# A change to a kernel

A Trainium2 kernel in raw Bass. Each change is traced through the code before it is run; then its result is given, and at the end why.

## The inputs

From the reference program:

~~~python
kernel_name = 'mk_seq_postln_d2_jaxref_r8_558f04'
~~~

The reference program's inputs, by name, type and shape:

~~~text
L0_attn_hidden_states: float32 [4, 512, 512]
L0_attn_Wq: float32 [512, 512]
L0_attn_Wk: float32 [128, 512]
L0_attn_Wv: float32 [128, 512]
L0_attn_Wo: float32 [512, 512]
L0_ffn_gate_qweight: int32 [64, 1376]
L0_ffn_gate_scales: float16 [4, 1376]
L0_ffn_gate_zeros: int32 [4, 172]
L0_ffn_up_qweight: int32 [64, 1376]
L0_ffn_up_scales: float16 [4, 1376]
L0_ffn_up_zeros: int32 [4, 172]
L0_ffn_down_qweight: int32 [172, 512]
L0_ffn_down_scales: float16 [11, 512]
L0_ffn_down_zeros: int32 [11, 64]
L1_attn_w_down: float32 [128, 512]
L1_attn_b_down: float32 [128]
L1_attn_w_up: float32 [512, 128]
L1_attn_b_up: float32 [512]
L1_attn_gate1: float32 []
L1_attn_hy_in_w: float32 [552, 128]
L1_attn_hy_conv_w: float32 [288, 1, 7]
L1_attn_hy_conv_b: float32 [288]
L1_attn_hy_dt_bias: float32 [4]
L1_attn_hy_A_log: float32 [4]
L1_attn_hy_D: float32 [4]
L1_attn_hy_fcD_w: float32 [4, 256]
L1_attn_hy_norm_w: float32 [256]
L1_attn_hy_out_w: float32 [128, 256]
L1_ffn_gate_w: int32 [512, 1792]
L1_ffn_gate_z: int32 [4, 1792]
L1_ffn_gate_s: float32 [4, 1792]
L1_ffn_up_w: int32 [512, 1792]
L1_ffn_up_z: int32 [4, 1792]
L1_ffn_up_s: float32 [4, 1792]
L1_ffn_down_w: int32 [1792, 512]
L1_ffn_down_z: int32 [14, 512]
L1_ffn_down_s: float32 [14, 512]
~~~

## The kernel

This version passes the check below. Parts that the changes do not touch are left out, as marked.

~~~python
from contextlib import ExitStack
import numpy as np
import concourse.bass as bass
from concourse import mybir
F32 = mybir.dt.float32
F16 = mybir.dt.float16
BF16 = mybir.dt.bfloat16
I32 = mybir.dt.int32
ACT = mybir.ActivationFunctionType
ALU = mybir.AluOpType
AX = mybir.AxisListType.X
P = 128
NB, S, D = 4, 512, 512
NI = S // P
NT = NB * NI
KD = D // P
NH, NKV, HD = 32, 8, 16
NREP = NH // NKV
QKV = (NH + 2 * NKV) * HD
QK = (NH + NKV) * HD
VW = 34
W_SCALE = 256.0
INTER0, INTER1 = 1376, 1792
PACK = 8
DM, DIN, DST, NHY = 128, 256, 16, 4
CONV = DIN + 2 * DST
PROJ = 2 * DIN + 2 * DST + 2 * NHY
MASKED = -1e30
EPS = 1e-5
def bcast(ap, axis, n):
    shape = list(ap.shape)
    shape.insert(axis, n)
    return ap.unsqueeze(axis).broadcast_to(shape)
class Own:
    def __init__(self, eng, sem):
        self.eng, self.sem, self.base, self.n = eng, sem, 0, 0
    def did(self, ins):
        ins.then_inc(self.sem, 1)
        self.n += 1
        return self.base + self.n
    def wait(self, mark):
        self.eng.wait_ge(self.sem, mark)
    def link(self, ins):
        self.wait(self.did(ins))
    def enter(self, i, per):
        self.start, self.per = self.base + self.n, per
        self.base, self.n = self.start + i * per, 0
    def leave(self, times):
        assert self.n == self.per, f"steps of the loop's body: {self.n}, not {self.per}"
        self.base, self.n = self.start + times * self.per, 0
class Ffn:
    def __init__(self, inter):
        self.inter = inter
        self.tiles = [(f * P, min(P, inter - f * P)) for f in range(-(-inter // P))]
        self.n = len(self.tiles)
def units_of_batch():
    out = []
    for i in range(NI):
        w = (i + 1) * P
        g = 512 // w
        out += [(i, w, h, g) for h in range(0, NH, g)]
    return out
NLD1 = 14
DVE_LOOP = 109
POOL_LOOP = 48
DVE_LOOP1 = 183
UNITS = units_of_batch()
NU = len(UNITS)
OG = 8
NOG = NH // OG
LAST = {i: max(n for n, u in enumerate(UNITS) if u[0] == i) for i in range(NI)}
OG_END = {}
# ... lines 73 to 76 left out
NGU = 2 * F0.n
H2 = S // 2
G_AT = {1 + 2 * n * 4 // 3: n for n in range(NGU)}
U_AT = {1 + (2 * n + 1) * 4 // 3: n for n in range(NGU)}
OUT6 = [(LAST[i] + 7, LAST[i] + 11) for i in range(NI)]
G_SLOT = {n: u for u, n in G_AT.items()}
GU_BANK = {}
for _u, _n in sorted(G_AT.items()):
    _busy = any(lo - 2 <= _u <= hi for lo, hi in OUT6)
    GU_BANK[_n] = 7 if _busy or GU_BANK.get(_n - 1) == 6 else 6
GU_PREV = {n: max([m for m in range(n) if GU_BANK[m] == GU_BANK[n]], default=None) for n in range(NGU)}
DOWN0 = max(U_AT) + 3
DP = 5
DOWN_AT = {DOWN0 + (DP + 1) * i + k: (i, k) for i in range(NI) for k in range(DP)}
Y_AT = {DOWN0 + (DP + 1) * i + DP: i for i in range(NI)}
FTR_AT = {DOWN0 + 8 + 5 * i: i for i in range(NI - 1)}
UEND = NU + 17
W1C = 448
CHG = [(k, c) for k in "gu" for c in range(0, INTER1, W1C)]
ND1 = 4
NC1R = len(CHG) + ND1
W1_AT = {6 + 7 * c: c for c in range(NC1R)}
HW = INTER0 // 2
CH0 = [(k, g, c, HW) for k in "gu" for g in range(KD) for c in (0, HW)] + [("d", g, 0, D) for g in range(F0.n)]
CH0_AT = {1 + 3 * c: c for c in range(len(CH0))}
F1 = Ffn(INTER1)
NG1 = 2 * F1.n
PASS_AT = (0, 16)
MIX = 32
HEAD = MIX + 6
GU1 = [0] + [PASS_AT[0] + k for k in range(1, 14)] + [15] + [PASS_AT[1] + k for k in range(1, 14)]
GU1_AT = {u: n for n, u in enumerate(GU1)}
# ... lines 109 to 114 left out
def build(nc, A):
    ctx = ExitStack()
    sems = {}
    def sem(name):
        if name not in sems:
            sems[name] = ctx.enter_context(nc.semaphore(name))
        return sems[name]
    def allocator(stack):
        return lambda name, shape, dt=F32: stack.enter_context(nc.sbuf_tensor(name, shape, dt))
    f0, f1 = Ffn(INTER0), Ffn(INTER1)
    with ctx:
        sb = allocator(ctx)
        ps = ctx.enter_context(nc.psum_tensor("ps", [P, 8, 512], F32))
        identf = sb("identf", [P, P])
        identh = sb("identh", [P, P], F16)
        identb = sb("identb", [P, P], BF16)
        mask = sb("mask", [P, P], BF16)
        neghalf = sb("neghalf", [P, 4])
        L = ExitStack()
# ... lines 134 to 138 left out
        wqkv = lb("wqkv", [P, KD, QKV])
        wo = lb("wo", [P, KD, D])
        xin = lb("xin", [P, NI, D])
        V = lb("V", [P, NI, NKV, VW], F16)
# ... lines 143 to 160 left out
        LI = ExitStack()
# ... lines 162 to 164 left out
        xT = lb("xT", [P, 2, KD, P])
# ... lines 166 to 170 left out
        LS = ExitStack()
# ... lines 172 to 183 left out
        y16 = lb("y16", [P, 2, D], F16)
# ... lines 185 to 193 left out
        C = ExitStack()
# ... lines 195 to 203 left out
        x2a = cb("x2a", [P, NB, D])
        CX = ExitStack()
# ... lines 206 to 227 left out
        CB = cb("CB", [P, 16])
        Rf = cb("Rf", [P, 3, 3, NHY])
        Sb = cb("Sb", [P, 3, 3, NHY])
        M = cb("M", [P, NB, NB, NHY])
# ... lines 232 to 247 left out
        rstdd = cb("rstdd", [P, 2])
        C.close()
        zs_dram = {k: nc.dram_tensor(f"zs_{k}", [16, INTER0], F16, kind="Internal").ap() for k in "gud"}
        x2_dram = nc.dram_tensor("x2_dram", [NT, P, D], F32, kind="Internal").ap()
        w1_dram = {k: [nc.dram_tensor(f"w1_{k}{p}", [KD, P, INTER1] if k in "gu" else [f1.n, P, D], F16, kind="Internal").ap() for p in "hl"]
                   for k in "gud"}
        w1_rows = {k: A[f"q1{k}"].rearrange("(g p) n -> g p n", p=P) for k in "gud"}
        x2_blocks = x2_dram.rearrange("(l i) p d -> i p l d", l=NB)
        out_tiles = A["out"].rearrange("b (i p) d -> b i p d", p=P)
        x_rows = A["x"].rearrange("b (i p) d -> b p i d", p=P)
        block = ctx.enter_context(nc.Block())
        def w1_chunk(f, c):
            last = isinstance(f, int) and f == NB - 1
            if c < len(CHG):
                k, c0 = CHG[c]
                return k, 0 if last else f + 1, slice(c0, c0 + W1C), W1C
            return "d", ND1 * f + c - len(CHG), slice(0, D), D
        def one(ap, g, cols):
            return ap[bass.ds(g, 1), :, cols].rearrange("o p n -> (o p) n")
        NC1L = len(CHG) + f1.n - ND1 * (NB - 1)
        NC1 = NC1R * (NB - 1) + NC1L
        def gu_bank(b, n):
            return GU_BANK[n] if b is not None else 6 + n % 2
        def down_bank(b, i):
            return 7 if b is not None else 6 + i % 2
        def rows0(k, g):
            return min(P, INTER0 - g * P) if k == "d" else P
        t1 = yy[:, :, :].rearrange("p a b -> p (a b)")[:, 0:3 * CONV].rearrange("p (l c) -> p l c", l=3)
        t2 = ty[:, :, :].rearrange("p a b -> p (a b)")[:, 0:2 * CONV].rearrange("p (l c) -> p l c", l=2)
# ... lines 277 to 281 left out
        def xs_b(m):
            return bcast(xc[:, m, 0:DIN].rearrange("p (h c) -> p h c", h=NHY), 1, NB)
        def m_b(m):
            return bcast(M[:, :, m, :], 3, DIN // NHY)
        def w1_load(sp, c, k, g, cols, n):
            sp.wait_ge(sem("w1_lo"), c)
            sp.sem_inc(sem("sp_seen"), 1)
            sp.dma_start(vq[:, 0:n].bitcast(I32), one(w1_rows[k], g, cols)).then_inc(sem("ld_w1c"), 16)
            sp.dma_start(vz[:, 0:n], A[f"z1{k}"][bass.ds(g, 1), cols].rearrange("o n -> (o n)").partition_broadcast(P)).then_inc(sem("ld_w1c"), 16)
            sp.dma_start(vs[:, 0:n], A[f"s1{k}"][bass.ds(g, 1), cols].rearrange("o n -> (o n)").partition_broadcast(P)).then_inc(sem("ld_w1c"), 16)
        def w1_store(sp, c, k, g, cols, n):
            sp.wait_ge(sem("w1_lo"), c + 1)
            sp.sem_inc(sem("sp_seen"), 1)
            sp.dma_start(one(w1_dram[k][0], g, cols), vh[:, 0:n]).then_inc(sem("st_w1"), 16)
            sp.dma_start(one(w1_dram[k][1], g, cols), vl[:, 0:n]).then_inc(sem("st_w1"), 16)
        def sp_round(sp, f, last=False):
            n = NC1L if last else NC1R
            for c in range(n + 1):
                if c < n:
                    w1_load(sp, NC1R * f + c, *w1_chunk(f, c))
                if c:
                    w1_store(sp, NC1R * f + c - 1, *w1_chunk(f, c - 1))
        def load_x(sp, b):
            sp.wait_ge(sem("x1_sum"), NI * b)
            sp.sem_inc(sem("sp_seen"), 1)
            sp.dma_start(xin[:, :, :], x_rows[bass.ds(b, 1)].rearrange("o p i d -> (o p) i d")).then_inc(sem("ld_x"), 16)
        @block.sync
        def _(sp):
            sp.dma_start(xin[:, :, :], x_rows[0]).then_inc(sem("ld_x"), 16)
            for name, t in (("wqkvT", wqkv), ("woT", wo)):
                sp.dma_start(t[:, :, :], A[name].rearrange("(k p) n -> p k n", p=P)).then_inc(sem("ld_wa"), 16)
            sp.dma_start(costab[:, :, :], A["cos"].rearrange("(i p) n -> p i n", p=P)).then_inc(sem("ld_wa"), 16)
            sp.dma_start(sintab[:, :, :], A["sin"].rearrange("(i p) n -> p i n", p=P)).then_inc(sem("ld_wa"), 16)
            sp.dma_start(shift[:, :], A["shift"]).then_inc(sem("ld_shift"), 16)
            for n, k in enumerate("gud"):
                G, N8 = (KD, INTER0 // PACK) if k in "gu" else (f0.n, D // PACK)
                if n:
                    sp.wait_ge(sem("zk_done"), n)
# ... lines 320 to 323 left out
                r = rows0(k, g)
                mi = "gud".index(k)
                sp.wait_ge(sem("st_zs"), 16 * (mi + 1))
                if c >= 2:
                    sp.wait_ge(sem("deq_d"), c - 1)
                src = bcast(A[f"q0{k}"][g * 16:g * 16 + r // PACK, c0:c0 + n], 1, PACK)
                sp.dma_start(pk[0:r, c % 2, 0:n], src).then_inc(sem(f"ld_pk{c % 2}"), 16)
                sp.dma_start(zb[0:r, c % 2, 0:n], zs_dram[k][g, c0:c0 + n].partition_broadcast(r)).then_inc(sem(f"ld_pk{c % 2}"), 16)
                sp.dma_start(w0[k][1][0:r, g, c0:c0 + n], A[f"s0{k}"][g, c0:c0 + n].partition_broadcast(r)).then_inc(sem(f"ld_pk{c % 2}"), 16)
            load_x(sp, 1)
            sp.wait_ge(sem("w0_ready"), 1)
            with sp.Fori(0, NB - 2) as f:
                sp_round(sp, f)
                load_x(sp, f + 2)
            sp_round(sp, NB - 2)
            sp_round(sp, NB - 1, last=True)
            sp.wait_ge(sem("loop_act"), 1)
            sp.wait_ge(sem("loop_dve"), 1)
            sp.wait_ge(sem("loop_pe"), 1)
            sp.wait_ge(sem("loop_pool"), 1)
            sp.wait_ge(sem("st_x2"), 16 * NT)
            sp.dma_start(x2a[:, :, :], x2_blocks[0]).then_inc(sem("ld_x2"), 16)
            sp.dma_start(wdT[:, :, :], A["wdT"].rearrange("(k p) n -> p k n", p=P)).then_inc(sem("ld_wd"), 16)
# ... lines 347 to 368 left out
            def results(f):
                for l in range(NB):
                    sp.wait_ge(sem("out_ready"), NB * f + l + 1)
                    sp.sem_inc(sem("sp_seen"), 1)
                    sp.dma_start(out_tiles[l, bass.ds(f, 1)].rearrange("o p d -> (o p) d"), x3r[:, l, :]).then_inc(sem("st_out"), 16)
            def load_x2(s):
                sp.wait_ge(sem("x3_sum"), NB * s)
                sp.sem_inc(sem("sp_seen"), 1)
                sp.dma_start(x2a[:, :, :], x2_blocks[bass.ds(s, 1)].rearrange("o p l d -> (o p) l d")).then_inc(sem("ld_x2"), 16)
            load_x2(1)
            with sp.Fori(0, NI - 2) as f:
# ... lines 380 to 384 left out
        def w1_prep(pool, own, c, n):
            pool.wait_ge(sem("ld_w1c"), 48 * (c + 1))
            q, z, hi, lo = (t[:, 0:n] for t in (vq, vz, vh, vl))
            own.link(pool.tensor_tensor(q.bitcast(I32), q.bitcast(I32), z, ALU.subtract))
            pool.sem_inc(sem("w1_i"), 1)
            own.link(pool.tensor_scalar(q, q.bitcast(I32), W_SCALE, 0.0, ALU.mult, ALU.add))
            own.link(pool.tensor_tensor(q, q, vs[:, 0:n], ALU.mult))
            pool.sem_inc(sem("w1_i"), 1)
            pool.wait_ge(sem("st_w1"), 32 * c)
            pool.sem_inc(sem("w1_i"), 1)
            own.link(pool.tensor_scalar(hi, q, 1.0, 0.0, ALU.mult, ALU.add))
            pool.tensor_tensor(lo, q, hi, ALU.subtract).then_inc(sem("w1_lo"), 1)
        def round_pool(pool, own, b, f):
# ... lines 398 to 402 left out
            for u in range(UEND):
# ... lines 404 to 421 left out
                if f is not None:
# ... lines 423 to 428 left out
                    if u - 1 in Y_AT:
# ... lines 430 to 432 left out
                        pool.wait_ge(sem("x2_done"), NI * f + i + 1)
                        pool.dma_start(x2_dram[bass.ds(NI * f + i, 1)].rearrange("o p d -> (o p) d"), x1r[:, i, :]).then_inc(sem("st_x2"), 16)
        def round1_pool(pool, s, f):
            def ffn(u):
                if f is not None:
                    if u - 2 in GU1_AT:
                        n = GU1_AT[u - 2]
                        j, half = divmod(n, 2)
                        cols = slice(half * H2, half * H2 + H2)
                        pool.wait_ge(sem("f1_hi"), NG1 * f + n + 1)
                        pool.tensor_tensor(int1[1][:, j, cols], prod1[:, n % 2, :], int1[0][:, j, cols], ALU.subtract).then_inc(sem("f1_lo"), 1)
                    if u in OUT1_AT:
                        i = OUT1_AT[u]
                        pool.wait_ge(sem("ve4"), NB * f + i + 1)
                        pool.tensor_tensor(rstdd[:, i % 2:i % 2 + 1], ved[:, i % 2:i % 2 + 1], neghalf[:, 0:1], ALU.pow).then_inc(sem("rstd4"), 1)
# ... lines 448 to 475 left out
        def layer1_pool(pool):
            pool.wait_ge(sem("loop_act"), 1)
            pool.wait_ge(sem("loop_dve"), 1)
            pool.wait_ge(sem("loop_pe"), 1)
            round1_pool(pool, 0, None)
            with pool.Fori(0, NI - 1) as f:
                round1_pool(pool, f + 1, f)
            round1_pool(pool, None, NI - 1)
        @block.gpsimd
        def _(pool):
            own = Own(pool, sem("own_pool"))
            own.did(pool.memset(identf[:, :], 0.0))
            own.did(pool.memset(identh[:, :], 0.0))
            own.did(pool.memset(identb[:, :], 0.0))
            own.link(pool.memset(mask[:, :], 0.0))
            for t in (identf, identh, identb):
                own.did(pool.affine_select(out=t[:, :], in_=t[:, :], compare_op=ALU.not_equal, fill=1.0, base=0,
                                           pattern=[[-1, P]], channel_multiplier=1))
            own.did(pool.affine_select(out=mask[:, :], in_=mask[:, :], compare_op=ALU.is_ge, fill=MASKED, base=0,
                                       pattern=[[-1, P]], channel_multiplier=1))
            own.did(pool.memset(neghalf[:, :], -0.5))
            own.did(pool.memset(V[:, :, :, 2 * HD + 1:VW], 0.0))
            own.did(pool.memset(stk[:, :, :, :, :, :], 0.0))
            own.link(pool.memset(V[:, :, :, 2 * HD:2 * HD + 1], 1.0))
            pool.sem_inc(sem("consts"), 1)
            round_pool(pool, own, 0, None)
            with pool.Fori(0, NB - 1) as f:
                own.enter(f, POOL_LOOP)
                round_pool(pool, own, f + 1, f)
                own.leave(NB - 1)
            round_pool(pool, own, None, NB - 1)
            pool.sem_inc(sem("loop_pool"), 1)
            layer1_pool(pool)
        def stage_act(act, b, i):
            act.wait_ge(sem("qk"), NI * b + i + 1)
            if i:
                act.wait_ge(sem("str"), 4 * NI * b + 4 * i)
            q = qk[:, i % 2, 0:NH * HD].rearrange("p (h c) -> p h c", h=NH)
            k = qk[:, i % 2, NH * HD:QK].rearrange("p (h c) -> p h c", h=NKV)
            act.activation(stq[:, :, 0:4:2, :], bcast(q, 2, 2), ACT.Copy, scale=HD ** -0.5)
            act.activation(stk[:, :, 0, 0, 0:2, :], bcast(k, 2, 2), ACT.Copy)
            act.activation(stk[:, :, 1, 1, 0:2, :], bcast(k, 2, 2), ACT.Copy)
            vp = ps[:, 1 + 2 * (i % 2), QK - 512:QKV - 512].rearrange("p (g c) -> p g c", g=NKV)
            act.activation(V[:, i, :, 0:HD], vp, ACT.Copy).then_inc(sem("st_hi"), 1)
            for gi in (0, 2):
                act.wait_ge(sem("str"), 4 * NI * b + 4 * i + gi + 1)
                dst = (qT if gi < 2 else kT)[:, 0:8, i * P:(i + 1) * P]
                act.activation(dst, ps[:, 4, :].bitcast(F16).rearrange("p (a n) -> p a n", a=8), ACT.Copy).then_inc(sem("ste_act"), 1)
        def projections_act(act, b):
            for i in range(NI):
                act.wait_ge(sem("xtr"), NI * b + i + 1)
                if i >= 2:
                    act.wait_ge(sem("proj"), NI * b + i - 1)
                act.activation(xT[:, i % 2, :, :].rearrange("p k n -> p (k n)"), ps[:, 6 + i % 2, :], ACT.Copy).then_inc(sem("xte"), 1)
                if i >= 1:
                    stage_act(act, b, i - 1)
            stage_act(act, b, NI - 1)
        def ffn0_input_act(act, b, i):
            act.wait_ge(sem("ftr"), NI * b + i + 1)
            act.activation(xh[:, :, i * P:(i + 1) * P], ps[:, 6, :].rearrange("p (k n) -> p k n", k=KD), ACT.Copy).then_inc(sem("fxh"), 1)
        def round_act(act, b, f):
            if b is not None:
                projections_act(act, b)
            for u in range(UEND):
                if f is not None and u - 1 in U_AT:
                    n = U_AT[u - 1]
                    r = f0.tiles[n // 2][1]
                    act.wait_ge(sem("f0_gu"), NGU * f + n + 1)
                    if n >= 2:
                        act.wait_ge(sem("f0_prod"), NGU * f + n - 1)
                    act.activation(sg[0:r, n % 2, :], ps[0:r, gu_bank(b, n), 0:H2], ACT.Tanh, scale=0.5 / W_SCALE).then_inc(sem("f0_sg"), 1)
                if b is not None:
                    if 2 <= u <= NU + 1:
                        v = u - 2
                        i, w, h0, g = UNITS[v]
                        act.wait_ge(sem("ptr"), NU * b + v + 1)
                        if v >= 3:
                            act.wait_ge(sem("pv"), NU * b + v - 2)
                        act.activation(pth[:, v % 3, 0:g * w], ps[:, 2 + v % 2, 0:g * w], ACT.Copy).then_inc(sem("pth"), 1)
                    if u < NU:
                        i, w, h0, g = UNITS[u]
                        act.wait_ge(sem("nmax"), NU * b + u + 1)
                        if u >= 2:
                            act.wait_ge(sem("ptr"), NU * b + u - 1)
                        for x in range(g):
                            ins = act.activation(Pe[:, u % 2, x * w:(x + 1) * w], ps[:, u % 2, x * w:(x + 1) * w], ACT.Exp,
                                                 bias=nmax[:, u % 4, x:x + 1])
                        ins.then_inc(sem("exp"), 1)
                    for i in range(NI):
                        if u == LAST[i] + 8:
                            act.wait_ge(sem("atr"), NI * b + i + 1)
                            act.activation(aT[:, :, :].rearrange("p k n -> p (k n)"), ps[:, 6, :], ACT.Copy).then_inc(sem("ate"), 1)
                    if u - 1 in FTR_AT:
                        ffn0_input_act(act, b, FTR_AT[u - 1])
                if f is not None:
                    if u - 3 in U_AT:
                        n = U_AT[u - 3]
                        j, half = divmod(n, 2)
                        r = f0.tiles[j][1]
                        act.wait_ge(sem("f0_prod"), NGU * f + n + 1)
                        act.activation(int0[0][0:r, j, half * H2:half * H2 + H2], prod[0:r, n % 2, :], ACT.Copy).then_inc(sem("f0_hi"), 1)
                    if u in Y_AT:
                        i = Y_AT[u]
                        act.wait_ge(sem("f0_down"), NI * f + i + 1)
                        if i >= 2:
                            act.wait_ge(sem("x2_sum"), NI * f + i - 1)
                        act.activation(y16[:, i % 2, :], ps[:, down_bank(b, i), :], ACT.Copy, scale=1.0 / W_SCALE).then_inc(sem("y16"), 1)
            if b is not None:
                ffn0_input_act(act, b, NI - 1)
        def ssm_input_act(act, q):
            act.wait_ge(sem("h_in"), q + 1)
            act.activation(xraw[:, :, 0:DIN], ps[:, 2:2 + NB, DIN:2 * DIN], ACT.Copy)
            bc = ps[:, 7, 0:NB * 64].rearrange("p (l c) -> p l c", l=NB)
            act.activation(xraw[:, :, DIN:CONV], bc[:, :, 0:2 * DST], ACT.Copy)
            act.activation(dtr[:, :, :], bc[:, :, 2 * DST:2 * DST + 2 * NHY], ACT.Copy).then_inc(sem("h_raw"), 1)
            act.activation(zg[:, :, :], ps[:, 2:2 + NB, 0:DIN], ACT.Silu).then_inc(sem("h_z"), 1)
        def adapter_input_act(act, s, at):
            if at == 0:
                for l in range(NB):
                    act.wait_ge(sem("c1_tr"), NB * s + l + 1)
                    act.activation(xTb[:, :, l * P:(l + 1) * P], ps[:, 2 + l, :].rearrange("p (k n) -> p k n", k=KD), ACT.Copy).then_inc(sem("c1_te"), 1)
            if at == 1:
                act.wait_ge(sem("c1_dn"), s + 1)
                act.activation(xmid[:, :], ps[:, 6, :], ACT.Gelu, bias=bdn[:, 0:1]).then_inc(sem("xmid"), 1)
            if at == 2:
                ssm_input_act(act, 2 * s)
        def round1_act(act, s, f, more):
            for u in range(UEND1):
                if f is not None:
# ... lines 605 to 610 left out
                    if u - 2 in GU1_AT:
                        n = GU1_AT[u - 2]
                        j, half = divmod(n, 2)
                        act.wait_ge(sem("f1_prod"), NG1 * f + n + 1)
                        act.activation(int1[0][:, j, half * H2:half * H2 + H2], prod1[:, n % 2, :], ACT.Copy).then_inc(sem("f1_hi"), 1)
                if s is not None:
                    if more:
                        adapter_input_act(act, s + 1, u - HEAD)
                    for p in range(2):
# ... lines 620 to 636 left out
                        if at == 14:
                            act.wait_ge(sem("h_ytr"), q + 1)
                            act.activation(yT[:, :, :], ps[:, 2:4, :], ACT.Copy).then_inc(sem("h_yT"), 1)
                    if u == MIX + 5:
                        for l in range(NB):
                            act.wait_ge(sem("x3tr"), NB * s + l + 1)
                            act.activation(x3h[:, :, l * P:(l + 1) * P], ps[:, 2 + l, :].rearrange("p (k n) -> p k n", k=KD), ACT.Copy).then_inc(sem("x3h"), 1)
        def layer1_act(act):
            act.wait_ge(sem("loop_dve"), 1)
            act.wait_ge(sem("loop_pe"), 1)
            act.wait_ge(sem("loop_pool"), 1)
            for at in range(3):
                if at == 1:
                    act.wait_ge(sem("ld_wd"), 32)
                if at == 2:
                    act.wait_ge(sem("alog"), 1)
                    act.activation(A8[:, :], A8[:, :], ACT.Exp)
                    act.activation(al[:, 1:2], al[:, 0:1], ACT.Exp, scale=-1.0).then_inc(sem("c_exp"), 1)
                adapter_input_act(act, 0, at)
            round1_act(act, 0, None, True)
            with act.Fori(0, NI - 2) as f:
                round1_act(act, f + 1, f, True)
            round1_act(act, NI - 1, NI - 2, False)
            round1_act(act, None, NI - 1, False)
        @block.scalar
        def _(act):
            act.wait_ge(sem("consts"), 1)
            round_act(act, 0, None)
            with act.Fori(0, NB - 1) as f:
                round_act(act, f + 1, f)
            round_act(act, None, NB - 1)
            act.sem_inc(sem("loop_act"), 1)
            layer1_act(act)
        def layer_norm_1(dve, own, r, st, m, v, ready):
            own.link(dve.bn_stats(st[:, :], r))
            dve.sem_inc(sem("bn"), 1)
            own.link(dve.bn_aggr(m, st[:, :]))
            dve.tensor_scalar(v, m[:, 1:2], EPS, None, ALU.add).then_inc(ready, 1)
        def rope(dve, own, b, i):
            dve.wait_ge(sem("proj"), NI * b + i + 1)
            base = 2 * (i % 2)
            src = ps[:, base:base + 2, :].rearrange("p k n -> p (k n)")[:, 0:QK].rearrange("p (h c t) -> p h c t", h=NH + NKV, t=2)
# ... lines 679 to 691 left out
            for v in (0, 1):
                own.did(dve.tensor_tensor(stk[:, :, v, v, 2:4, :], bcast(k, 2, 2), stk[:, :, v, v, 0:2, :], ALU.subtract))
            vp = ps[:, base + 1, QK - 512:QKV - 512].rearrange("p (g c) -> p g c", g=NKV)
            own.link(dve.tensor_tensor(V[:, i, :, HD:2 * HD], vp, V[:, i, :, 0:HD], ALU.subtract))
            dve.sem_inc(sem("st_lo"), 1)
            for gi in (1, 3):
                dve.wait_ge(sem("str"), 4 * NI * b + 4 * i + gi + 1)
                dst = (qT if gi < 2 else kT)[:, 8:16, i * P:(i + 1) * P]
                dve.tensor_copy(dst, ps[:, 5, :].bitcast(F16).rearrange("p (a n) -> p a n", a=8)).then_inc(sem("ste_dve"), 1)
        def out_bank(dve, own, b, v):
            n = OG_END[v]
            i, q = n // NOG, n % NOG
            dve.wait_ge(sem("pv"), NU * b + v + 1)
            if q == 0 and i >= 2:
                dve.wait_ge(sem("atr"), NI * b + i - 1)
            O = ps[:, 4 + n % 2, :].rearrange("p (h c) -> p h c", h=OG)
# ... lines 708 to 714 left out
        def ffn0_input_dve(dve, b, i):
            dve.wait_ge(sem("fxh"), NI * b + i + 1)
            dve.tensor_tensor(xl[:, :, i * P:(i + 1) * P], ps[:, 6, :].rearrange("p (k n) -> p k n", k=KD), xh[:, :, i * P:(i + 1) * P],
                              ALU.subtract).then_inc(sem("fxl"), 1)
        def dequant_dve(dve, own, c):
            k, g, c0, n = CH0[c]
            r = rows0(k, g)
            dve.wait_ge(sem(f"ld_pk{c % 2}"), 48 * (c // 2 + 1))
            own.link(dve.tensor_scalar(nib[0:r, c % 2, 0:n], pk[0:r, c % 2, 0:n], shift[0:r, 0:1], 15, ALU.logical_shift_right, ALU.bitwise_and))
            dve.scalar_tensor_tensor(out=w0[k][0][0:r, g, c0:c0 + n], in0=nib[0:r, c % 2, 0:n], scalar=W_SCALE,
                                     in1=zb[0:r, c % 2, 0:n], op0=ALU.mult, op1=ALU.subtract).then_inc(sem("deq_d"), 1)
        def round_dve(dve, own, b, f):
# ... lines 727 to 732 left out
            for u in range(UEND):
                if b is not None and 3 <= u <= NU + 2:
                    v = u - 3
                    i, w, h0, g = UNITS[v]
                    dve.wait_ge(sem("pth"), NU * b + v + 1)
                    if v >= 3:
                        dve.wait_ge(sem("pv"), NU * b + v - 2)
                    dve.tensor_tensor(ptl[:, v % 3, 0:g * w], ps[:, 2 + v % 2, 0:g * w], pth[:, v % 3, 0:g * w], ALU.subtract).then_inc(sem("ptl"), 1)
                if f is not None and u - 2 in U_AT:
# ... lines 742 to 749 left out
                if b is not None and u < NU:
                    i, w, h0, g = UNITS[u]
                    dve.wait_ge(sem("score"), NU * b + u + 1)
                    if u >= 4:
                        dve.wait_ge(sem("exp"), NU * b + u - 3)
                    dve.tensor_reduce(nmax[:, u % 4, 0:g], ps[:, u % 2, 0:g * w].rearrange("p (g w) -> p g w", g=g), AX, ALU.max,
                                      negate=True).then_inc(sem("nmax"), 1)
                if f is None and u in CH0_AT:
                    dequant_dve(dve, own, CH0_AT[u])
# ... lines 759 to 771 left out
                            dve.sem_inc(sem("x1_sum"), 1)
# ... lines 773 to 779 left out
                if f is not None:
                    if u - 1 in Y_AT:
                        i = Y_AT[u - 1]
                        dve.wait_ge(sem("y16"), NI * f + i + 1)
                        own.link(dve.tensor_tensor(x1r[:, i, :], y16[:, i % 2, :], x1r[:, i, :], ALU.add))
                        dve.sem_inc(sem("x2_sum"), 1)
# ... lines 786 to 794 left out
                    dve.wait_ge(sem("st_x2"), 16 * NI * (f + 1))
# ... lines 796 to 960 left out
        def _(dve):
            own = Own(dve, sem("own_dve"))
            for n, k in enumerate("gud"):
                G, N8 = (KD, INTER0 // PACK) if k in "gu" else (f0.n, D // PACK)
                dve.wait_ge(sem("ld_zk"), 16 * (n + 1))
                z8 = zi[0:G, 0:N8 * PACK].rearrange("g (n j) -> g n j", j=PACK)
                for j in range(PACK):
                    m = own.did(dve.tensor_scalar(z8[:, :, j], zk[0:G, 0:N8], 4 * j, 15, ALU.logical_shift_right, ALU.bitwise_and))
                own.wait(m)
                dve.sem_inc(sem("zk_done"), 1)
                if n:
                    dve.wait_ge(sem("st_zs"), 16 * n)
                dve.tensor_scalar(zs[0:G, 0:N8 * PACK], zi[0:G, 0:N8 * PACK], W_SCALE, W_SCALE, ALU.mult, ALU.add).then_inc(sem("zs_done"), 1)
                dve.wait_ge(sem("zs_done"), n + 1)
            dve.wait_ge(sem("ld_shift"), 16)
            dve.wait_ge(sem("ld_wa"), 64)
            dve.wait_ge(sem("consts"), 1)
            round_dve(dve, own, 0, None)
            with dve.Fori(0, NB - 1) as f:
                own.enter(f, DVE_LOOP)
                round_dve(dve, own, f + 1, f)
                own.leave(NB - 1)
            round_dve(dve, own, None, NB - 1)
            dve.sem_inc(sem("loop_dve"), 1)
            layer1_dve(dve, own)
        def stage_transposes(pe, b, i):
            pe.wait_ge(sem("st_lo"), NI * b + i + 1)
            for gi in range(4):
                n = 4 * i + gi
                if gi % 2 == 0 and n >= 2:
                    pe.wait_ge(sem("ste_act"), 2 * NI * b + n // 2)
                if gi % 2 == 1 and n >= 2:
                    pe.wait_ge(sem("ste_dve"), 2 * NI * b + n // 2)
                dst = ps[:, 4 + gi % 2, :].bitcast(F16)
                for a in range(8):
                    if gi < 2:
                        src = stq[:, 2 * (8 * gi + a):2 * (8 * gi + a) + 2, :, :].rearrange("p h c d -> p (h c d)")
                    else:
                        g, var = divmod(8 * (gi - 2) + a, 2)
                        src = stk[:, g, var, :, :, :].rearrange("p e c d -> p (e c d)")
                    ins = pe.transpose(dst[:, a * P:(a + 1) * P], src, identh[:, :])
                ins.then_inc(sem("str"), 1)
        def projections_pe(pe, b, f):
            pe.wait_ge(sem("ld_x"), 16 * (b + 1))
            def xtr(i):
                for k in range(KD):
                    ins = pe.transpose(ps[:, 6 + i % 2, k * P:(k + 1) * P], xin[:, i, k * P:(k + 1) * P], identf[:, :])
                ins.then_inc(sem("xtr"), 1)
            if f is not None:
                pe.wait_ge(sem("fxl"), NI * b)
            xtr(0)
            xtr(1)
            for i in range(NI):
                pe.wait_ge(sem("xte"), NI * b + i + 1)
                if i >= 2:
                    pe.wait_ge(sem("st_lo"), NI * b + i - 1)
                for k in range(KD):
                    pe.matmul(ps[:, 2 * (i % 2), :], xT[:, i % 2, k, :], wqkv[:, k, 0:512], start=(k == 0), stop=(k == KD - 1))
                for k in range(KD):
                    ins = pe.matmul(ps[:, 2 * (i % 2) + 1, 0:QKV - 512], xT[:, i % 2, k, :], wqkv[:, k, 512:QKV], start=(k == 0), stop=(k == KD - 1))
                ins.then_inc(sem("proj"), 1)
                if i + 2 < NI:
                    xtr(i + 2)
                if i >= 1:
                    stage_transposes(pe, b, i - 1)
            stage_transposes(pe, b, NI - 1)
            pe.wait_ge(sem("ste_act"), 2 * NI * (b + 1))
            pe.wait_ge(sem("ste_dve"), 2 * NI * (b + 1))
        def ffn0_input_pe(pe, b, i):
            pe.wait_ge(sem("x1"), NI * b + i + 1)
            pe.wait_ge(sem("x1_sum"), NI * b + max(i, NI - 2) + 1)
            if i:
                pe.wait_ge(sem("fxl"), NI * b + i)
            for k in range(KD):
                ins = pe.transpose(ps[:, 6, k * P:(k + 1) * P], x1[:, i, k * P:(k + 1) * P], identf[:, :])
            ins.then_inc(sem("ftr"), 1)
        def ffn0_gate_up_pe(pe, b, f, n, m):
# ... lines 1038 to 1040 left out
            if m == "g":
                before = GU_PREV[n] if b is not None else (n - 2 if n >= 2 else None)
                if before is not None:
                    pe.wait_ge(sem("f0_prod"), NGU * f + before + 1)
                if b is not None and GU_BANK[n] == 6:
                    done = sum(hi < G_SLOT[n] for lo, hi in OUT6)
                    if done:
                        pe.wait_ge(sem("x1_sum"), NI * b + done)
            at = 0
            for k in range(KD):
# ... lines 1051 to 1056 left out
        def ffn0_down_pe(pe, b, f, i, piece):
            ahead = 1 if b is not None else 2
            if piece == 0:
# ... lines 1060 to 1062 left out
                if i >= ahead:
                    pe.wait_ge(sem("y16"), NI * f + i - ahead + 1)
            steps = [(j, r, pi, pw) for j, (_, r) in enumerate(f0.tiles) for pi, pw in ((0, 0), (0, 1), (1, 0))]
            each = -(-len(steps) // DP)
            for at in range(piece * each, min(len(steps), piece * each + each)):
                j, r, pi, pw = steps[at]
                ins = pe.matmul(ps[:, down_bank(b, i), :], int0[pi][0:r, j, i * P:(i + 1) * P], w0["d"][pw][0:r, j, :],
                                start=(at == 0), stop=(at == len(steps) - 1))
            if piece == DP - 1:
                ins.then_inc(sem("f0_down"), 1)
        def round_pe(pe, b, f):
            if b is not None:
                if f is not None:
                    pe.wait_ge(sem("stk_zero"), f + 1)
                projections_pe(pe, b, f)
            else:
                pe.wait_ge(sem("fxl"), NI * NB)
            for u in range(UEND):
                if b is not None:
                    if u < NU:
                        i, w, h0, g = UNITS[u]
                        if u >= 2:
                            pe.wait_ge(sem("exp"), NU * b + u - 1)
                        for x in range(g):
                            h = h0 + x
                            pe.matmul(ps[:, u % 2, x * w:(x + 1) * w], qT[:, h // 2, i * P:(i + 1) * P], kT[:, 2 * (h // NREP) + h % 2, 0:w],
                                      start=True, stop=False)
                            ins = pe.matmul(ps[:, u % 2, (x + 1) * w - P:(x + 1) * w], identb[:, :], mask[:, :], start=False, stop=True)
                        ins.then_inc(sem("score"), 1)
                    if 2 <= u <= NU + 1:
                        v = u - 2
                        i, w, h0, g = UNITS[v]
                        pe.wait_ge(sem("exp"), NU * b + v + 1)
                        if v >= 2:
                            pe.wait_ge(sem("ptl"), NU * b + v - 1)
                        for c in range(0, g * w, P):
                            ins = pe.transpose(ps[:, 2 + v % 2, c:c + P], Pe[:, v % 2, c:c + P], identf[:, :])
                        ins.then_inc(sem("ptr"), 1)
                    if 4 <= u <= NU + 3:
                        v = u - 4
                        i, w, h0, g = UNITS[v]
                        pe.wait_ge(sem("ptl"), NU * b + v + 1)
                        n = i * NOG + h0 // OG
                        if h0 % OG == 0 and n >= 2:
                            pe.wait_ge(sem("o_read"), NI * NOG * b + n - 1)
                        for x in range(g):
                            h = h0 + x
                            dst = ps[:, 4 + n % 2, (h % OG) * 64:(h % OG) * 64 + VW]
                            for part, src in ((0, pth), (1, ptl)):
                                for j in range(i + 1):
                                    c = x * w + j * P
                                    ins = pe.matmul(dst, src[:, v % 3, c:c + P], V[:, j, h // NREP, :],
                                                    start=(part == 0 and j == 0), stop=(part == 1 and j == i))
                        ins.then_inc(sem("pv"), 1)
                    for i in range(NI):
                        if u == LAST[i] + 7:
                            pe.wait_ge(sem("attn"), NI * b + i + 1)
                            if f is not None:
                                pe.wait_ge(sem("f0_prod"), NGU * f + 1 + max(n for n in range(NGU) if GU_BANK[n] == 6 and G_SLOT[n] < u))
                            if i == NI - 1:
                                pe.wait_ge(sem("fxl"), NI * b + i)
                            elif i:
                                pe.wait_ge(sem("x1_sum"), NI * b + i)
                            for k in range(KD):
                                ins = pe.transpose(ps[:, 6, k * P:(k + 1) * P], attn[:, i % 2, k * P:(k + 1) * P], identf[:, :])
                            ins.then_inc(sem("atr"), 1)
                        if u == LAST[i] + 9:
                            pe.wait_ge(sem("ate"), NI * b + i + 1)
                            for k in range(KD):
                                ins = pe.matmul(ps[:, 6, :], aT[:, k, :], wo[:, k, :], start=(k == 0), stop=(k == KD - 1))
                            ins.then_inc(sem("wo"), 1)
                    if u in FTR_AT:
                        ffn0_input_pe(pe, b, FTR_AT[u])
                if f is not None:
                    if u in G_AT:
                        ffn0_gate_up_pe(pe, b, f, G_AT[u], "g")
                    if u in U_AT:
                        ffn0_gate_up_pe(pe, b, f, U_AT[u], "u")
                    if u in DOWN_AT:
                        ffn0_down_pe(pe, b, f, *DOWN_AT[u])
            if b is not None:
                ffn0_input_pe(pe, b, NI - 1)
        def ssm_input_pe(pe, u_):
            for l in range(NB):
                lhs = u_[:, l * P:(l + 1) * P]
                pe.matmul(ps[:, 2 + l, :], lhs, inwT[:, 0:512], start=True, stop=True)
                ins = pe.matmul(ps[:, 7, l * 64:l * 64 + PROJ - 512], lhs, inwT[:, 512:PROJ], start=True, stop=True)
            ins.then_inc(sem("h_in"), 1)
        def adapter_input_pe(pe, s, at, first):
            if at == 0:
                pe.wait_ge(sem("ld_x2"), 16 * (s + 1))
                if not first:
                    pe.wait_ge(sem("x3l"), NB * s)
                for l in range(NB):
                    for k in range(KD):
                        ins = pe.transpose(ps[:, 2 + l, k * P:(k + 1) * P], x2a[:, l, k * P:(k + 1) * P], identf[:, :])
                    ins.then_inc(sem("c1_tr"), 1)
            if at == 1:
# ... lines 1161 to 1164 left out
            if at == 2:
                pe.wait_ge(sem("xmid"), s + 1)
                ssm_input_pe(pe, xmid)
        def round1_pe(pe, s, f, more):
            if f is not None:
                pe.wait_ge(sem("x3l"), NB * (f + 1))
            steps = [(j, pi, pw) for j in range(f1.n) for pi, pw in ((0, 0), (0, 1), (1, 0))]
            for u in range(UEND1):
                if s is not None:
# ... lines 1174 to 1191 left out
                    if u == MIX + 1:
                        pe.wait_ge(sem("hT"), s + 1)
                        for l in range(NB):
                            pe.matmul(ps[:, 2 + l, :], uT[:, l * P:(l + 1) * P], wuT[:, :], start=True, stop=True).then_inc(sem("up"), 1)
                    if u == MIX + 5:
                        for l in range(NB):
# ... lines 1198 to 1231 left out
        def layer1_pe(pe):
            pe.wait_ge(sem("loop_act"), 1)
            pe.wait_ge(sem("loop_dve"), 1)
            for at in range(3):
                if at == 1:
                    pe.wait_ge(sem("ld_wd"), 32)
                if at == 2:
                    pe.wait_ge(sem("ld_w1"), 16 * NLD1)
                    pe.wait_ge(sem("c_small"), 1)
                adapter_input_pe(pe, 0, at, True)
            round1_pe(pe, 0, None, True)
            pe.wait_ge(sem("ld_wf"), 16 * 6)
            with pe.Fori(0, NI - 2) as f:
                round1_pe(pe, f + 1, f, True)
            round1_pe(pe, NI - 1, NI - 2, False)
            round1_pe(pe, None, NI - 1, False)
        @block.tensor
        def _(pe):
            pe.wait_ge(sem("consts"), 1)
            pe.wait_ge(sem("ld_wa"), 64)
            round_pe(pe, 0, None)
            pe.wait_ge(sem("w0_ready"), 1)
            with pe.Fori(0, NB - 1) as f:
                round_pe(pe, f + 1, f)
            round_pe(pe, None, NB - 1)
            pe.sem_inc(sem("loop_pe"), 1)
            layer1_pe(pe)
def rope_tables():
    inv = (1.0 / 10000.0 ** (np.arange(0, HD, 2, dtype=np.float32) / HD)).astype(np.float32)
    f = np.arange(S, dtype=np.float32)[:, None] * inv[None, :]
    c, s = np.cos(f), np.sin(f)
    return np.repeat(c, 2, axis=1), np.stack([-s, s], axis=-1).reshape(S, HD)
def kernel(**inputs):
    import concourse.bacc as _bacc
    from concourse.bass_utils import run_bass_kernel_spmd as _run
    a = {k: np.asarray(v) for k, v in inputs.items()}
    cos, sin = rope_tables()
# ... lines 1269 to 1289 left out
    A = {k[3:]: nc.dram_tensor(k, v.shape, mybir.dt.from_np(v.dtype), kind="ExternalInput").ap() for k, v in data.items()}
    A["out"] = nc.dram_tensor("out", (NB, S, D), F32, kind="ExternalOutput").ap()
# ... lines 1292 to 1294 left out
~~~

## The check

Each version is built for the chip and then run in the instruction-level simulator with its race detector on. The run must end, and the outputs must be finite and agree with the reference within bounds. A version can fail by a data race, a semaphore race, a deadlock, NaN or inf, wrong values, a read of memory that it has not written, or a refusal by the build. The simulator fills memory that was never written with NaN and refuses most reads of bytes that still belong to an earlier tile.

## Change 1, to the kernel above

~~~diff
--- before.py
+++ after.py
@@ -91,11 +91,13 @@
 Y_AT = {DOWN0 + (DP + 1) * i + DP: i for i in range(NI)}
 FTR_AT = {DOWN0 + 8 + 5 * i: i for i in range(NI - 1)}
 UEND = NU + 17
+NEXT = NU + 4
 W1C = 448
 CHG = [(k, c) for k in "gu" for c in range(0, INTER1, W1C)]
 ND1 = 4
 NC1R = len(CHG) + ND1
 W1_AT = {6 + 7 * c: c for c in range(NC1R)}
+X_AT = [min(NC1R, (LAST[i] + 14) // 7) for i in range(NI)]
 HW = INTER0 // 2
 CH0 = [(k, g, c, HW) for k in "gu" for g in range(KD) for c in (0, HW)] + [("d", g, 0, D) for g in range(F0.n)]
 CH0_AT = {1 + 3 * c: c for c in range(len(CH0))}
@@ -254,7 +256,7 @@
         w1_rows = {k: A[f"q1{k}"].rearrange("(g p) n -> g p n", p=P) for k in "gud"}
         x2_blocks = x2_dram.rearrange("(l i) p d -> i p l d", l=NB)
         out_tiles = A["out"].rearrange("b (i p) d -> b i p d", p=P)
-        x_rows = A["x"].rearrange("b (i p) d -> b p i d", p=P)
+        x_tiles = A["x"].rearrange("b (i p) d -> i b p d", p=P)
         block = ctx.enter_context(nc.Block())
         def w1_chunk(f, c):
             last = isinstance(f, int) and f == NB - 1
@@ -294,20 +296,24 @@
             sp.sem_inc(sem("sp_seen"), 1)
             sp.dma_start(one(w1_dram[k][0], g, cols), vh[:, 0:n]).then_inc(sem("st_w1"), 16)
             sp.dma_start(one(w1_dram[k][1], g, cols), vl[:, 0:n]).then_inc(sem("st_w1"), 16)
-        def sp_round(sp, f, last=False):
+        def sp_round(sp, f, last=False, more=False):
             n = NC1L if last else NC1R
             for c in range(n + 1):
                 if c < n:
                     w1_load(sp, NC1R * f + c, *w1_chunk(f, c))
                 if c:
                     w1_store(sp, NC1R * f + c - 1, *w1_chunk(f, c - 1))
-        def load_x(sp, b):
-            sp.wait_ge(sem("x1_sum"), NI * b)
+                for i in range(NI):
+                    if more and c == X_AT[i]:
+                        load_x(sp, f + 2, i)
+        def load_x(sp, b, i):
+            sp.wait_ge(sem("x1_sum"), NI * b - NI + i + 1)
             sp.sem_inc(sem("sp_seen"), 1)
-            sp.dma_start(xin[:, :, :], x_rows[bass.ds(b, 1)].rearrange("o p i d -> (o p) i d")).then_inc(sem("ld_x"), 16)
+            sp.dma_start(xin[:, i, :], x_tiles[i, bass.ds(b, 1)].rearrange("o p d -> (o p) d")).then_inc(sem(f"ld_x{i}"), 16)
         @block.sync
         def _(sp):
-            sp.dma_start(xin[:, :, :], x_rows[0]).then_inc(sem("ld_x"), 16)
+            for i in range(NI):
+                sp.dma_start(xin[:, i, :], x_tiles[i, 0]).then_inc(sem(f"ld_x{i}"), 16)
             for name, t in (("wqkvT", wqkv), ("woT", wo)):
                 sp.dma_start(t[:, :, :], A[name].rearrange("(k p) n -> p k n", p=P)).then_inc(sem("ld_wa"), 16)
             sp.dma_start(costab[:, :, :], A["cos"].rearrange("(i p) n -> p i n", p=P)).then_inc(sem("ld_wa"), 16)
@@ -330,11 +336,11 @@
                 sp.dma_start(pk[0:r, c % 2, 0:n], src).then_inc(sem(f"ld_pk{c % 2}"), 16)
                 sp.dma_start(zb[0:r, c % 2, 0:n], zs_dram[k][g, c0:c0 + n].partition_broadcast(r)).then_inc(sem(f"ld_pk{c % 2}"), 16)
                 sp.dma_start(w0[k][1][0:r, g, c0:c0 + n], A[f"s0{k}"][g, c0:c0 + n].partition_broadcast(r)).then_inc(sem(f"ld_pk{c % 2}"), 16)
-            load_x(sp, 1)
+            for i in range(NI):
+                load_x(sp, 1, i)
             sp.wait_ge(sem("w0_ready"), 1)
             with sp.Fori(0, NB - 2) as f:
-                sp_round(sp, f)
-                load_x(sp, f + 2)
+                sp_round(sp, f, more=True)
             sp_round(sp, NB - 2)
             sp_round(sp, NB - 1, last=True)
             sp.wait_ge(sem("loop_act"), 1)
@@ -521,19 +527,20 @@
                 act.wait_ge(sem("str"), 4 * NI * b + 4 * i + gi + 1)
                 dst = (qT if gi < 2 else kT)[:, 0:8, i * P:(i + 1) * P]
                 act.activation(dst, ps[:, 4, :].bitcast(F16).rearrange("p (a n) -> p a n", a=8), ACT.Copy).then_inc(sem("ste_act"), 1)
+        def feature_major_act(act, b, i, bank):
+            act.wait_ge(sem("xtr"), NI * b + i + 1)
+            if i >= 2:
+                act.wait_ge(sem("proj"), NI * b + i - 1)
+            act.activation(xT[:, i % 2, :, :].rearrange("p k n -> p (k n)"), ps[:, bank, :], ACT.Copy).then_inc(sem("xte"), 1)
         def projections_act(act, b):
+            for i in (2, 3):
+                feature_major_act(act, b, i, 4 + i)
             for i in range(NI):
-                act.wait_ge(sem("xtr"), NI * b + i + 1)
-                if i >= 2:
-                    act.wait_ge(sem("proj"), NI * b + i - 1)
-                act.activation(xT[:, i % 2, :, :].rearrange("p k n -> p (k n)"), ps[:, 6 + i % 2, :], ACT.Copy).then_inc(sem("xte"), 1)
-                if i >= 1:
-                    stage_act(act, b, i - 1)
-            stage_act(act, b, NI - 1)
+                stage_act(act, b, i)
         def ffn0_input_act(act, b, i):
             act.wait_ge(sem("ftr"), NI * b + i + 1)
             act.activation(xh[:, :, i * P:(i + 1) * P], ps[:, 6, :].rearrange("p (k n) -> p k n", k=KD), ACT.Copy).then_inc(sem("fxh"), 1)
-        def round_act(act, b, f):
+        def round_act(act, b, f, more):
             if b is not None:
                 projections_act(act, b)
             for u in range(UEND):
@@ -544,6 +551,8 @@
                     if n >= 2:
                         act.wait_ge(sem("f0_prod"), NGU * f + n - 1)
                     act.activation(sg[0:r, n % 2, :], ps[0:r, gu_bank(b, n), 0:H2], ACT.Tanh, scale=0.5 / W_SCALE).then_inc(sem("f0_sg"), 1)
+                if more and u - NEXT - 1 in (0, 1):
+                    feature_major_act(act, b + 1, u - NEXT - 1, 7)
                 if b is not None:
                     if 2 <= u <= NU + 1:
                         v = u - 2
@@ -661,10 +670,13 @@
         @block.scalar
         def _(act):
             act.wait_ge(sem("consts"), 1)
-            round_act(act, 0, None)
-            with act.Fori(0, NB - 1) as f:
-                round_act(act, f + 1, f)
-            round_act(act, None, NB - 1)
+            for i in (0, 1):
+                feature_major_act(act, 0, i, 7)
+            round_act(act, 0, None, True)
+            with act.Fori(0, NB - 2) as f:
+                round_act(act, f + 1, f, True)
+            round_act(act, NB - 1, NB - 2, False)
+            round_act(act, None, NB - 1, False)
             act.sem_inc(sem("loop_act"), 1)
             layer1_act(act)
         def layer_norm_1(dve, own, r, st, m, v, ready):
@@ -1000,29 +1012,37 @@
                         src = stk[:, g, var, :, :, :].rearrange("p e c d -> p (e c d)")
                     ins = pe.transpose(dst[:, a * P:(a + 1) * P], src, identh[:, :])
                 ins.then_inc(sem("str"), 1)
+        def x_transposes_pe(pe, b, i, bank):
+            pe.wait_ge(sem(f"ld_x{i}"), 16 * (b + 1))
+            for k in range(KD):
+                ins = pe.transpose(ps[:, bank, k * P:(k + 1) * P], xin[:, i, k * P:(k + 1) * P], identf[:, :])
+            ins.then_inc(sem("xtr"), 1)
+        def project_pe(pe, b, i):
+            pe.wait_ge(sem("xte"), NI * b + i + 1)
+            if i >= 2:
+                pe.wait_ge(sem("st_lo"), NI * b + i - 1)
+            for k in range(KD):
+                pe.matmul(ps[:, 2 * (i % 2), :], xT[:, i % 2, k, :], wqkv[:, k, 0:512], start=(k == 0), stop=(k == KD - 1))
+            for k in range(KD):
+                ins = pe.matmul(ps[:, 2 * (i % 2) + 1, 0:QKV - 512], xT[:, i % 2, k, :], wqkv[:, k, 512:QKV], start=(k == 0), stop=(k == KD - 1))
+            ins.then_inc(sem("proj"), 1)
+        def first_projections_pe(pe, b, at):
+            if at == 0:
+                x_transposes_pe(pe, b, 0, 7)
+            if at == 1:
+                project_pe(pe, b, 0)
+                x_transposes_pe(pe, b, 1, 7)
+            if at == 2:
+                project_pe(pe, b, 1)
         def projections_pe(pe, b, f):
-            pe.wait_ge(sem("ld_x"), 16 * (b + 1))
-            def xtr(i):
-                for k in range(KD):
-                    ins = pe.transpose(ps[:, 6 + i % 2, k * P:(k + 1) * P], xin[:, i, k * P:(k + 1) * P], identf[:, :])
-                ins.then_inc(sem("xtr"), 1)
             if f is not None:
                 pe.wait_ge(sem("fxl"), NI * b)
-            xtr(0)
-            xtr(1)
-            for i in range(NI):
-                pe.wait_ge(sem("xte"), NI * b + i + 1)
-                if i >= 2:
-                    pe.wait_ge(sem("st_lo"), NI * b + i - 1)
-                for k in range(KD):
-                    pe.matmul(ps[:, 2 * (i % 2), :], xT[:, i % 2, k, :], wqkv[:, k, 0:512], start=(k == 0), stop=(k == KD - 1))
-                for k in range(KD):
-                    ins = pe.matmul(ps[:, 2 * (i % 2) + 1, 0:QKV - 512], xT[:, i % 2, k, :], wqkv[:, k, 512:QKV], start=(k == 0), stop=(k == KD - 1))
-                ins.then_inc(sem("proj"), 1)
-                if i + 2 < NI:
-                    xtr(i + 2)
-                if i >= 1:
-                    stage_transposes(pe, b, i - 1)
+            x_transposes_pe(pe, b, 2, 6)
+            x_transposes_pe(pe, b, 3, 7)
+            stage_transposes(pe, b, 0)
+            for i in (2, 3):
+                project_pe(pe, b, i)
+                stage_transposes(pe, b, i - 1)
             stage_transposes(pe, b, NI - 1)
             pe.wait_ge(sem("ste_act"), 2 * NI * (b + 1))
             pe.wait_ge(sem("ste_dve"), 2 * NI * (b + 1))
@@ -1070,7 +1090,7 @@
                                 start=(at == 0), stop=(at == len(steps) - 1))
             if piece == DP - 1:
                 ins.then_inc(sem("f0_down"), 1)
-        def round_pe(pe, b, f):
+        def round_pe(pe, b, f, more):
             if b is not None:
                 if f is not None:
                     pe.wait_ge(sem("stk_zero"), f + 1)
@@ -1131,6 +1151,10 @@
                             for k in range(KD):
                                 ins = pe.matmul(ps[:, 6, :], aT[:, k, :], wo[:, k, :], start=(k == 0), stop=(k == KD - 1))
                             ins.then_inc(sem("wo"), 1)
+                    if more and u - NEXT in (0, 1, 2):
+                        if u == NEXT and f is not None:
+                            pe.wait_ge(sem("y16"), NI * (f + 1))
+                        first_projections_pe(pe, b + 1, u - NEXT)
                     if u in FTR_AT:
                         ffn0_input_pe(pe, b, FTR_AT[u])
                 if f is not None:
@@ -1249,11 +1273,14 @@
         def _(pe):
             pe.wait_ge(sem("consts"), 1)
             pe.wait_ge(sem("ld_wa"), 64)
-            round_pe(pe, 0, None)
+            for at in range(3):
+                first_projections_pe(pe, 0, at)
+            round_pe(pe, 0, None, True)
             pe.wait_ge(sem("w0_ready"), 1)
-            with pe.Fori(0, NB - 1) as f:
-                round_pe(pe, f + 1, f)
-            round_pe(pe, None, NB - 1)
+            with pe.Fori(0, NB - 2) as f:
+                round_pe(pe, f + 1, f, True)
+            round_pe(pe, NB - 1, NB - 2, False)
+            round_pe(pe, None, NB - 1, False)
             pe.sem_inc(sem("loop_pe"), 1)
             layer1_pe(pe)
 def rope_tables():
~~~

### Trace

1. Hunks in order.
- Constants: `NEXT = NU + 4`, `X_AT`.
- DRAM view: `x_rows` becomes `x_tiles` "i b p d".
- SP: `sp_round` gains `more`. `load_x` moves one tile `xin[:, i, :]` on `ld_x{i}` and waits for its own `x1_sum`. There are four initial loads and four for batch 1.
- ACT: `feature_major_act` (bank to `xT`) is split out. Tiles 0 and 1 go at u = NEXT+1 and NEXT+2 of the round before, from bank 7; tiles 2 and 3 go from banks 6 and 7 at the round's start. The loop is peeled to NB-2 trips.
- PE: `x_transposes_pe`, `project_pe` and `first_projections_pe` run at u = NEXT..NEXT+2 with a `y16` wait. `projections_pe` is shortened and the loop is peeled.

2. Constants. Units per i are 8, 16, 32, 32, so NU = 88, LAST = 7, 23, 55, 87, NEXT = 92 and UEND = 105. NGU = 22, the last `U_AT` is 58 and DOWN0 = 61. Downs run u = 61..83 and `Y_AT` is 66, 72, 78, 84. NC1R = 8+4 = 12. `X_AT` = [21//7, 37//7, 69//7, min(12, 101//7)] = [3, 5, 9, 12]. `range(n + 1)` is 0..12, so all four loads are emitted.

3. Shapes. `x_tiles[i, 0]` is [128, 512], as is `xin[:, i, :]`. `x_tiles[i, bass.ds(b, 1)]` is [1, 128, 512], and "o p d -> (o p) d" makes it [128, 512], the same form as `out_tiles`. These are legal plain SP DMAs.

4. Can SP stall on the new waits? `load_x(f+2, i)` waits `x1_sum` >= 4(f+1)+i+1, which is batch f+1, tile i, in the round that `sp_round(f)` serves. The sums come near u = 18, 34, 66 and 98. At c = 3, load 3 and store 2 are already issued, and Pool's chunk 3 is at u = 27. At c = 5 and c = 9, Pool needs the next unissued chunk only at u = 48 and u = 76. At c = 12 nothing more of the round follows. No cycle forms. For batch 1 the loads come after the `deq_d` waits. The last of these asks for 25, which DVE reaches at u = 73, before PE needs `ld_x0` >= 32 at u = 92. PE at 92 and 93 asks only for tiles 0 and 1, whose sums do not depend on u = 92.

5. Can a load overwrite an `xin` tile still read? Its PE transpose precedes that tile's attention and `wo`. The residual read is in left-out DVE lines. The old load waited for four sums, so the fourth marked tile 3 as released; the lower counts appear once per tile in the same printed `dve.sem_inc(sem("x1_sum"), 1)`. A remaining wait on the old `ld_x` cannot be seen. DVE needs none of its own, since PE waits all four `ld_x{i}` before any stage transpose. Each semaphore has one DMA in flight, because the next load follows PE's use of the former, so the Trainium skill's warning about two DMAs sharing one semaphore is not met.

6. Bank 7 at u = 92. In round 0 its last reader is the copy of tile 3, and `project_pe(3)` waited for `xte`. In rounds with f, the downs use bank 7 to u = 83 and ACT reads them at u = 84. `pe.wait_ge(sem("y16"), NI * (f + 1))` waits for the fourth read. Tile 1 overwrites tile 0 in bank 7 only after `project_pe(b, 0)` waits `xte`. Tile 3 follows project 1, which waited for tile 1's copy. Closed.

7. Banks 0 and 1 at u = 93. The last score unit is 87. PE at u = 89 waits `exp` >= NU*b+88, and `exp` itself waits for `nmax`, so both readers are done. Banks 2 and 3 at u = 94: the last transpose is v = 87, and PE at u = 91 waits `ptl` >= NU*b+88, which follows `pth`. After u = 94 PE writes only bank 6 until the next round. Projection results for tiles 0 and 1 survive until rope, and `project_pe(2)` and `project_pe(3)` wait `st_lo` +1 and +2.

8. `xT` slots. Copies of tiles 0 and 1 carry no `proj` wait. The former readers are projections 2 and 3 of batch b, issued on PE before the new transposes. The TensorE page of the Trainium skill says matmuls start and complete in program order, so `xtr` implies those reads ended. Copies 2 and 3 wait `proj` +1 and +2. Closed.

9. Handshake at the seam. PE 92 transpose 0; ACT 93 copy; PE 93 project 0 and transpose 1; ACT 94 copy; PE 94 `atr`, then project 1; ACT 95 waits `atr`. PE's `attn` wait at 94 needs DVE work on earlier `pv`. Each wait points backward. At startup the same order runs with no earlier bank use.

10. Does moving proj above the `stk_zero` wait expose `stk`? The setter is in left-out lines. Rope may now start before PE's `pe.wait_ge(sem("stk_zero"), f + 1)`. ACT's writes of `stk` come after copies 2 and 3, whose `xtr` increments come from transposes issued after that wait. DVE's printed `stk` writes subtract ACT's halves and need them first. The order survives by another path.

11. Are overlaid staging buffers reused too early? Allocations are left out. Rope follows DVE's own `fxl` of tile 3, whose `fxh` and `ftr` prove PE's last reads. ACT also waits that `ftr` before staging. `V` is overwritten only after `qk`; proj 0 at u = 93 follows the last PV at u = 91. If `xT` shared bytes with `Pe`, its last reader is PE u = 89, before `xtr`. Other overlaps cannot be told.

12. The new order inside `projections`. PE does transposes 2 and 3, stage 0, project 2, stage 1, project 3, stage 2, stage 3. ACT does copies 2 and 3, then stages 0..3. Copy 3 needs proj 1, already issued. Stage 0 needs `qk` 1 from proj 0, and PE's stage 0 needs `st_lo` 1. Project 2 writes banks 0 and 1 after that. Bank 6 for transpose 2 follows `fxl` NI*b. No cycle.

13. Peeling. `more` holds for b = 0, 1, 2, making batches 1, 2, 3. The b = 3 round has `more` False, and so has the drain. The counts of `xtr`, `xte` and `proj` stay four per batch. DVE and Pool loops, with their 109 and 48 steps, gain no instruction.

14. Weighing. No printed line yields a fault. The riskiest new access is the early transpose into bank 7, closed by the `y16` wait; next is the `stk` order, closed through `xtr`. The residue lies in hidden overlays and DVE lines. The forecast is a pass.

Verdict before the run: it passes the check (chance of passing: 84 in 100).

### Result

The version failed with a data race.

~~~text
RaceCondition: Single-core race (core 0)
WRITE(x2a) without proper synchronization with prior op READ(x2a) which is PE instruction #8410, but this WRITE is only synchronized with PE instructions through #8400. The current op is SDMA packets on HWDGE queue of SP (qSPDynamicHW) engines 0,1,2,3,4,5,6,7,8,9,10,11,12,13,14,15 (#338 on engine 0).
Prior Instruction I-17102 :  PE Matmult out=[dt.float32@ps_set+2176:[[4096, 128], [1, 128]]] in=[dt.float32@identf_set:[[128, 128], [1, 128]], dt.float32@x2a_set+1152:[[2048, 128], [1, 128]]] start_tensor_calc=True stop_tensor_calc=True is_transpose=True tile_size=(128, 128) tile_position=(0, 0) 
Current Instruction I-690 :  SP DMACopy wait:S[st_x2]>=256 out=[dt.float32@x2a_set:[[2048, 128], [512, 4], [1, 512]]] in=[dt.float32@x2_dram_set:[[512, 128], [262144, 4], [1, 512]]] queue=qSPDynamicHW mode=Copy oob_is_err=True cce_op=AluOpType.bypass single_packet=False ant_dge_precooked=True  update:S[ld_x2]+=16
~~~

## Trying a fix

The message says the SP load of `x2_blocks[0]` into `x2a` is ordered only behind PE #8400, while PE #8410 already read `x2a`. Output offset 2176 is bank 4, column 128, and 1152 is l = 2, k = 1. That is the tenth transpose of `adapter_input_pe`, so the first is #8401. Its guard is `ld_x2` >= 16. The change's `sem(f"ld_x{i}")` with i = 2 builds the same name, and `sem` returns one semaphore per name. Four tile-2 loads leave it at 64, so the waits for 16 to 64 at s = 0..3 all hold before any `x2a` load. The repair must separate the names at both tile loads and at PE's wait. Raising the layer-1 thresholds instead would keep two streams on one count and touch left-out waits, if any.

~~~diff
--- before.py
+++ after.py
@@ -310,9 +310,9 @@
             sp.wait_ge(sem("x1_sum"), NI * b - NI + i + 1)
             sp.sem_inc(sem("sp_seen"), 1)
-            sp.dma_start(xin[:, i, :], x_tiles[i, bass.ds(b, 1)].rearrange("o p d -> (o p) d")).then_inc(sem(f"ld_x{i}"), 16)
+            sp.dma_start(xin[:, i, :], x_tiles[i, bass.ds(b, 1)].rearrange("o p d -> (o p) d")).then_inc(sem(f"ld_xin{i}"), 16)
         @block.sync
         def _(sp):
             for i in range(NI):
-                sp.dma_start(xin[:, i, :], x_tiles[i, 0]).then_inc(sem(f"ld_x{i}"), 16)
+                sp.dma_start(xin[:, i, :], x_tiles[i, 0]).then_inc(sem(f"ld_xin{i}"), 16)
             for name, t in (("wqkvT", wqkv), ("woT", wo)):
                 sp.dma_start(t[:, :, :], A[name].rearrange("(k p) n -> p k n", p=P)).then_inc(sem("ld_wa"), 16)
@@ -1014,5 +1014,5 @@
                 ins.then_inc(sem("str"), 1)
         def x_transposes_pe(pe, b, i, bank):
-            pe.wait_ge(sem(f"ld_x{i}"), 16 * (b + 1))
+            pe.wait_ge(sem(f"ld_xin{i}"), 16 * (b + 1))
             for k in range(KD):
                 ins = pe.transpose(ps[:, bank, k * P:(k + 1) * P], xin[:, i, k * P:(k + 1) * P], identf[:, :])
~~~

With its own name, `ld_x2` starts layer 1 at zero, so PE's first adapter transpose waits for the real load, and later rounds count 16 per load as in the passing kernel. The tile semaphores keep their counts of 16 per batch. One more semaphore is used, a small risk. The loops of layer 0 had already run before the message, so a second race could hide only in layer 1, which the change leaves alone. Chance of passing: 94 in 100.

The patched version passed the check.

The pass confirms that separating the names removes the race and shows no second fault in the simulator; the patched version was not run on a chip. It cures the fault: `ld_x2` counts the `x2a` loads again, and the per-tile loads and early projections stay. It costs one more semaphore and gives up no overlap. The three renamed lines ran together, so none is proven alone. No other printed place needs mending.

## Why change 1 failed

One counter cannot stand for two streams when a wait reads its total as progress of one of them. The rule comes from the code's arithmetic and from `if name not in sems`, which hands back the existing semaphore. Before the change the `xin` loads counted on `ld_x`, so the same PE wait protected `x2a`. A chip would be harmed as well: PE could transpose bytes that the load has not yet delivered (not run).

The trace in hindsight. Step 5 is where the trace should have caught it: "Each semaphore has one DMA in flight, because the next load follows PE's use of the former". The clause describes the `xin` loads alone, and what it says of DMAs in flight is not where it broke. It looked at no other user of `ld_x0` to `ld_x3`, although the printed kernel has `.then_inc(sem("ld_x2"), 16)` on `x2a` loads and `adapter_input_pe` waits on `ld_x2`.

Step 1 had listed `ld_x{i}` unexpanded, and step 13 recounted `xtr`, `xte` and `proj` but not the load semaphores after the last batch. Step 14's "No printed line yields a fault" is therefore false.

The recounted constants hold: NU = 88, NEXT = 92, `X_AT` = [3, 5, 9, 12], and the last `deq_d` wait is 25, reached at u = 73. The `y16` order in step 6 also stands.

To carry over. When a change builds semaphore names from an index in a kernel that caches semaphores by name, expand every name and search all phases for it. Then carry its final count into each later wait.
